# A change to a kernel

A Trainium2 kernel in raw Bass. Each change is traced through the code before it is run; then its result is given, and at the end why.

## The inputs

The reference program's inputs, by name, type and shape:

~~~text
x: float32 [2, 512, 128]
ctx_1024: float32 [2, 154, 128]
mask_BxS2_bk0: bool [2, 154]
mask_BxS_ik0: int32 [2, 512]
L0_xattn_Wq: float32 [32, 128]
L0_xattn_bq: float32 [32]
L0_xattn_Wk: float32 [32, 128]
L0_xattn_bk: float32 [32]
L0_xattn_Wo: float32 [128, 1024]
L0_xattn_bo: float32 [128]
L0_ffn_ln1_w: float32 [128]
L0_ffn_ln1_b: float32 [128]
L0_ffn_ln2_w: float32 [128]
L0_ffn_ln2_b: float32 [128]
L0_ffn_conv_w: float32 [128, 1, 3]
L0_ffn_attn_w: float32 [128, 384]
L0_ffn_proj_w: float32 [128, 128]
L0_ffn_router_w: float32 [128, 4]
L0_ffn_expert_wv: float32 [4, 128, 1024]
L0_ffn_expert_proj: float32 [4, 512, 128]
L1_xattn_Wq: float32 [128, 1024]
L1_xattn_Wkv: float32 [128, 2048]
L1_xattn_Wout: float32 [1024, 128]
L1_xattn_bout: float32 [128]
L1_ffn_Win: float32 [128, 64]
L1_ffn_bin_: float32 [64]
L1_ffn_W1: float32 [64, 16]
L1_ffn_b1: float32 [64, 16]
L1_ffn_W2: float32 [64, 16]
L1_ffn_b2: float32 [64]
L1_ffn_Wout: float32 [64, 128]
L1_ffn_bout: float32 [128]
~~~

## The kernel

This version passes the check below. Parts that the changes do not touch are left out, as marked.

~~~python
from contextlib import ExitStack
import numpy as np
import concourse.bass as bass
from concourse import mybir
F32 = mybir.dt.float32
BF16 = mybir.dt.bfloat16
I32 = mybir.dt.int32
U8 = mybir.dt.uint8
ALU = mybir.AluOpType
ACT = mybir.ActivationFunctionType
AX = mybir.AxisListType
P = 128
B, T, D = 2, 512, 128
QT = T // P
NT = B * QT
KEYS = 154
# ... lines 17 to 19 left out
HB, HDB = 16, 8
HC, HDC = 16, 64
GH = 8
BANK_HEADS = ((0, 3), (3, 6), (6, 8))
UW = GH * KEYS
# ... lines 25 to 30 stand in the diff
M1 = 64
ROWS = 96
SPLIT = 9 * HDB
# ... lines 34 to 40 stand in the diff
    def __call__(self, ins):
        ins.then_inc(self.sem, 1)
        self.n += 1
    def wait(self):
        self.eng.wait_ge(self.sem, self.n)
class Carve:
    def __init__(self, tensor):
        self.t, self.at = tensor, 0
    def f32(self, cols, rows=P):
        a = self.t[0:rows, self.at:self.at + cols]
        self.at += cols
        return a
    def bf16(self, cols, rows=P):
        return self.f32(cols // 2, rows).bitcast(BF16)
def program(nc, t_in, out):
    ctx = ExitStack()
    with ctx:
        def sb(name, shape, dt=F32):
            return ctx.enter_context(nc.sbuf_tensor(name, shape, dt))
        def sem(name):
            return ctx.enter_context(nc.semaphore(name))
        X = sb("X", [P, NT, D])
        U = sb("U", [P, NT, D])
        XN = sb("XN", [P, NT, D])
        XT = sb("XT", [P, B, T])
        HT = sb("HT", [P, B, T + 2])
        HC2 = sb("HC2", [P, B, T])
        vec = sb("vec", [P, V_N])
        rowv = sb("rowv", [P, R_N, D])
        cst = sb("cst", [P, 3, P])
# ... lines 71 to 74 left out
        onesb = sb("onesb", [P, P], BF16)
# ... lines 76 to 86 left out
        mB = sb("mB", [P, B, HB, QT])
        nmf = sb("nmf", [HB * QT, 3, P])
        nm3 = sb("nm3", [HB * QT, B, 3, P], BF16)
# ... lines 90 to 96 stand in the diff
        WW = sb("WW", [P, GH, D])
        win2 = sb("win2", [P, P])
        cbias = sb("cbias", [P, D])
# ... lines 100 to 118 left out
        BIGW = 22000
# ... lines 120 to 146 left out
        at = c.at
# ... lines 148 to 151 left out
        c.at = at
        PTb = c.f32(8 * T).rearrange("p (n q) -> p n q", n=8)
        assert c.at <= BIGW, c.at
        c = Carve(big)
        wv = c.f32(E * 2 * FF).rearrange("p (e n) -> p e n", e=E)
# ... lines 157 to 164 stand in the diff
        RJ = c.f32(GH * B * T).rearrange("p (j t) -> p j t", j=GH)
        inner = c.f32(2 * B * T).rearrange("p (r t) -> p r t", r=2)
# ... lines 167 to 172 stand in the diff
        F_LN = 26
        F_LATE = 32
# ... lines 175 to 186 left out
        PREC = list(prec_jobs())
# ... lines 188 to 195 left out
        zeroed = sem("zeroed")
        zeroedB = sem("zeroedB")
        zeroedC = sem("zeroedC")
        LNS = ("a", "u", "b", "m", "c", "d")
# ... lines 200 to 203 left out
        ln_T = {n: sem(f"ln_T_{n}") for n in LNS if n != "u"}
        preA_mm, preA_act, ktA_ready = sem("preA_mm"), sem("preA_act"), sem("ktA_ready")
        bqA_ready, bias8_mm = sem("bqA_ready"), sem("bias8_mm")
        kzA_ready, part8_ready, brow_ready, consts_ready = sem("kzA_ready"), sem("part8_ready"), sem("brow_ready"), sem("consts_ready")
# ... lines 208 to 226 left out
        m_ready = [sem(f"m_ready{b}") for b in range(B)]
        st_mm, st_exp, av_step, yg_ready = sem("st_mm"), sem("st_exp"), sem("av_step"), sem("yg_ready")
# ... lines 229 to 236 stand in the diff
            "s_in_mm", "s_in_ready", "relu_ready", "ffn_mm", "ffn_added"))
        stored = sem("stored")
        own_dve = sem("own_dve")
# ... lines 240 to 246 stand in the diff
        PART_PIECES = ((0, 1), (3, 4), (2,))
        LAST = 2
# ... lines 249 to 254 left out
        M_TURN = 32 + 2
        M_MERGE = 32+10
# ... lines 257 to 265 stand in the diff
            if m < M_MERGE:
                return [((0, 1), 2 * (m % 3), s_mm, s_max, m + 1)]
# ... lines 268 to 271 left out
        ident = cst[:, 0, :]
# ... lines 273 to 275 left out
        def _(sp):
# ... lines 277 to 280 left out
            sp.wait_ge(zeroed, 1)
            sp.dma_start(wqA[0:HA * HDA], i["A_Wq"]).then_inc(ld_wq, 16)
            sp.dma_start(cst[:], i["consts"]).then_inc(ld_cst, 16)
            sp.dma_start(mask_words, i["mask_keys"].to_broadcast([HA, B * KEYS // 4])).then_inc(ld_mask, 16)
            sp.dma_start(rowv[:], i["rows"].unsqueeze(0).to_broadcast([P, R_N, D])).then_inc(ld_rows, 16)
            sp.dma_start(maskx[:], i["mask_x"]).then_inc(ld_rows, 16)
            sp.wait_ge(zeroed, Z_EARLY)
# ... lines 288 to 294 left out
            sp.wait_ge(zeroed, Z_WOUT)
            for j in range(2):
                sp.dma_start(woutZ[64 * j:64 * j + 64, :, j, :],
                             i["C_Wout"].rearrange("(c j e) o -> j e c o", j=2, e=HDC)[j]).then_inc(ld_c, 16)
            sp.dma_start(aqkv[:], i["B_qkv"].rearrange("p (s n) -> p s n", s=5)).then_inc(ld_b, 16)
# ... lines 300 to 305 stand in the diff
            for b in range(B):
# ... lines 307 to 310 left out
                for a in range(3):
                    sp.dma_start(ks[b][24 * a:24 * a + 24, :, :],
                                 scr_qk[b, 1].rearrange("a (d h) t -> (a d) h t", h=HB)).then_inc(stack_ready[b], 16)
                    for j in range(3):
                        r = 24 * a + 8 * j
                        sp.dma_start(qs[b][r:r + 8, :, :],
                                     scr_qk[b, 0, a].rearrange("(d h) t -> d h t", h=HB)).then_inc(stack_ready[b], 16)
            for b in range(B):
# ... lines 319 to 322 left out
                sp.dma_start(qs[b][SPLIT:SPLIT + 3, :, :],
                             scr_m[b].rearrange("a (h t) -> a h t", h=HB)).then_inc(m_ready[b], 16)
# ... lines 325 to 330 stand in the diff
            sp.wait_ge(stored, 16 * len(PIECES))
        @block.gpsimd
        def _(pool):
            pool.memset(wqA, 0.0).then_inc(zeroed, 1)
            pool.memset(ctxT[:, :, KEYS:KPAD], 0.0).then_inc(zeroed, 1)
            pool.memset(KzA, 0.0).then_inc(zeroed, 1)
            pool.memset(minus_half[:], -0.5).then_inc(zeroed, 1)
            pool.memset(onesb[:], 1.0).then_inc(zeroed, 1)
            pool.memset(browb, 0.0).then_inc(zeroed, 1)
            for r in range(2):
                pool.memset(PN[r][:, GH * P:BLK * P], 0.0).then_inc(zeroed, 1)
            pool.wait_ge(zeroed, Z_EARLY)
            def ln_rsqrt(name, seqs=range(B), tiles=None):
                for b in seqs:
                    pool.wait_ge(ln_var[name], b + 1)
                    s = slice(*(tiles or (b * QT, b * QT + QT)))
                    pool.tensor_tensor(rstd[:, s], ve[:, s], minus_half[:, s], ALU.pow).then_inc(ln_rstd[name], 1)
            def unit_norms(st, between={}):
                for u in range(UNITS[st]):
                    if u in between:
                        between[u]()
                    pool.wait_ge(unit_rec[st], u + 1)
                    if u >= 2:
                        pool.wait_ge(unit_turned[st], u - 1)
                    r = urec[:, u % 3, :].unsqueeze(2)
                    pn = PN[u % 2]
                    pool.tensor_tensor(pn[:, 0:GH * P].rearrange("p (h k) -> p h k", h=GH),
                                       Pt[u % 3][:, :, 0:KM], r.to_broadcast([P, GH, KM]), ALU.mult).then_inc(unit_norm[st], 1)
                    pool.tensor_tensor(pn[:, GH * P:BLK * P].rearrange("p (h k) -> p h k", h=GH)[:, :, 0:KR],
# ... lines 360 to 365 stand in the diff
            unit_norms("A", {NT - 1: lambda: ln_rsqrt("u", (0,))})
            ln_rsqrt("b", (0,))
            ln_rsqrt("u", (1,))
# ... lines 369 to 395 left out
            pool.wait_ge(zeroedB, 6)
# ... lines 397 to 414 stand in the diff
        def _(dve):
            own = Own(dve, own_dve)
            tile = lambda n: slice(n, n + 1)
            def ln_stats(name, src, b, ready, tiles=None):
                ready()
                lo, hi = tiles or (b * QT, b * QT + QT)
                for n in range(lo, hi):
                    own(dve.bn_stats(stats[:, n, :], src[:, n, :]))
                own.wait()
                for n in range(lo, hi):
                    own(dve.bn_aggr(mv[:, n, :], stats[:, n, :]))
                own.wait()
                s = slice(lo, hi)
                dve.tensor_scalar(ve[:, s], mv[:, s, 1], EPS, None, ALU.add).then_inc(ln_var[name], 1)
            def ln_apply(name, src, dst, b, tiles=None):
                dve.wait_ge(ln_rstd[name], b + 1)
                for n in range(*(tiles or (b * QT, b * QT + QT))):
                    dve.tensor_scalar(dst[:, n, :], src[:, n, :], mv[:, n, 0:1], rstd[:, tile(n)],
                                      ALU.subtract, ALU.mult).then_inc(ln_norm[name], 1)
# ... lines 434 to 477 left out
            def keys_by_head(b):
                dve.tensor_tensor(KzA[0:HA * HDA, b], KTA[:, b:b + 1, :].to_broadcast([32, HA, KEYS]),
                                  vec[0:32, V_HM:V_HM + HA].unsqueeze(2).to_broadcast([32, HA, KEYS]),
                                  ALU.mult).then_inc(kzA_ready, 1)
# ... lines 482 to 484 left out
            own.wait()
            dve.wait_ge(bias8_mm, 1)
            own(dve.scalar_tensor_tensor(bias8, PS[0:HA, 1, 0:B * KEYS], 0.5, mrow, ALU.mult, ALU.add))
            own.wait()
            parts = part8.rearrange("p a b k -> p a (b k)")
            own(dve.tensor_copy(parts[:, 0], bias8))
            own.wait()
            own(dve.tensor_tensor(rest8, bias8, parts[:, 0], ALU.subtract))
            own.wait()
            own(dve.tensor_copy(parts[:, 1], rest8))
            own.wait()
            dve.tensor_tensor(parts[:, 2], rest8, parts[:, 1], ALU.subtract).then_inc(part8_ready, 1)
            def x_plus(b, row):
                s = slice(QT * b, QT * b + QT)
                own(dve.tensor_tensor(X[:, s, :], X[:, s, :], row.unsqueeze(1).to_broadcast([P, QT, D]), ALU.add))
                own.wait()
            def constants():
# ... lines 502 to 507 stand in the diff
                own(dve.tensor_scalar(rowbias[:], rowbias[:], -1.0, 1.0, ALU.mult, ALU.add))
                own.wait()
                own(dve.tensor_scalar(rowbias[:], rowbias[:], -MASK_NEG, None, ALU.mult))
            ln_apply("a", X, XN, 0)
# ... lines 512 to 514 left out
            def ln_u_stats(b):
                ln_stats("u", X, b, lambda: dve.wait_ge(tile_added["A"], QT * b + QT))
            def ln_b_stats(b):
                ln_apply("u", X, U, b)
                ln_stats("b", U, b, lambda: dve.wait_ge(ln_norm["u"], QT * b + QT))
            def convolve(b):
                dve.wait_ge(ln_T["b"], b + 1)
                dve.wait_ge(zeroed, Z_ALL)
# ... lines 523 to 525 left out
                own.wait()
                own(dve.scalar_tensor_tensor(o, h[:, 1:T + 1], vec[:, V_CONV + 1:V_CONV + 2], o, ALU.mult, ALU.add))
                own.wait()
# ... lines 529 to 587 left out
            def normalise_outputs(b):
                for qt in range(QT):
# ... lines 590 to 596 left out
                    dve.tensor_tensor(yn[:, qt].rearrange("p (h d) -> p h d", h=HB), yv[:, :, 0:HDB],
                                      rB[:, n % 2, :].unsqueeze(2).to_broadcast([P, HB, HDB]), ALU.mult).then_inc(y_norm, 1)
            def add_attention(b):
                dve.wait_ge(proj_mm, b + 1)
                s = slice(QT * b, QT * b + QT)
                dve.tensor_tensor(U[:, s, :], PS[:, 5, :].rearrange("p (t d) -> p t d", t=QT), U[:, s, :],
                                  ALU.add).then_inc(attn_added, 1)
            def x_plus_u(b):
                s = slice(QT * b, QT * b + QT)
                own(dve.tensor_tensor(X[:, s, :], X[:, s, :], U[:, s, :], ALU.add))
                own.wait()
            def route(b):
# ... lines 609 to 611 left out
                dve.tensor_copy(lg[:, 0, s], L).then_inc(routed, 1)
                dve.wait_ge(routed, b + 1)
                own(dve.tensor_reduce(mx[:, 0, s], lg[:, 0, s], AX.X, ALU.max))
                own.wait()
                own(dve.tensor_tensor(lg[:, 1, s], lg[:, 0, s], mx[:, 0, s].unsqueeze(2).to_broadcast([P, QT, E]), ALU.is_equal))
                own.wait()
                own(dve.tensor_tensor(lg[:, 2, s], lg[:, 1, s],
                                      rowv[:, R_RANK, 0:QT * E].rearrange("p (n e) -> p n e", e=E), ALU.mult))
# ... lines 620 to 627 stand in the diff
                    dve.tensor_scalar(WW[:, j, :], wout2[:], vec[:, V_W2 + j:V_W2 + j + 1], None, ALU.mult).then_inc(ww_ready, 1)
                dve.tensor_scalar(b2r[:], ones[0:M1, :], vec[0:M1, V_B2:V_B2 + 1], None, ALU.mult).then_inc(b2_ready, 1)
                dve.wait_ge(cb_mm, 1)
                dve.tensor_tensor(cbias[:], PS[:, LN_BANK, 0:D], rowv[:, R_BOUT2, :], ALU.add).then_inc(cb_ready, 1)
            def ln_m(b):
                ln_stats("m", U, b, lambda: dve.wait_ge(attn_added, b + 1))
# ... lines 634 to 654 stand in the diff
            for m in range(M_TURN, M_MERGE):
# ... lines 656 to 665 left out
            add_attention(0)
            ln_m(0)
# ... lines 668 to 698 stand in the diff
                x_plus(1, rowv[:, R_BOUT1, :])
            def ln_d_first():
                ln_apply("d", X, XN, 0)
                dve.wait_ge(ln_norm["d"], QT)
# ... lines 703 to 712 stand in the diff
                def part(i):
                    i.then_inc(inner_ready, 1)
                c = slice(PARTS[b][0] * P, PARTS[b][1] * P)
# ... lines 716 to 728 left out
            def add_last(b):
                for k in PART_PIECES[b]:
                    (lo, hi), bank = PIECES[k]
                    dve.wait_ge(ffn_mm, k + 1)
                    dve.tensor_tensor(X[:, lo:hi, :], PS[:, bank, 0:(hi - lo) * D].rearrange("p (t d) -> p t d", d=D),
                                      X[:, lo:hi, :], ALU.add).then_inc(ffn_added, 1)
            add_tile("C", NT - 2)
# ... lines 736 to 739 left out
            add_tile("C", NT - 1)
# ... lines 741 to 751 left out
        def _(act):
            def copy(dst, src, scale=1.0):
                return act.activation(dst, src, ACT.Copy, scale=scale)
            def ln_out(name, dst, w=None, bias=None, seqs=range(B)):
                for b in seqs:
# ... lines 757 to 759 left out
                    else:
                        act.activation(dst[:, b, :], PS[:, LN_BANK, :], ACT.Identity,
                                       scale=w, bias=bias).then_inc(ln_T[name], 1)
# ... lines 763 to 774 left out
            def copy_A(m0, m1):
                for m in range(m0, m1):
                    kind, b, k = PREA[m]
# ... lines 778 to 786 left out
            def copy_C(n0, n1):
                for n in range(n0, n1):
                    kind, i, _ = PREC[n]
# ... lines 790 to 805 left out
                    elif kind == "vr":
                        g, b = i
                        copy(vwCr[:, b, g, :], PS[:, bank, 0:D]).then_inc(preC_act, 1)
                    else:
                        copy(XN[:, QT * i:QT * i + QT, :].rearrange("p t d -> p (t d)"), PS[:, bank, :]).then_inc(preC_act, 1)
            x_t = t_in["x"].rearrange("b (t p) d -> p b t d", p=P)
            for b in range(B):
                act.dma_start(X[:, QT * b:QT * b + QT, :], x_t[:, b]).then_inc(ld_x[b], 16)
# ... lines 814 to 823 left out
            ln_out("b", HT[:, :, 2:T + 2], *ln1, seqs=(1,))
            copy_C(F_LN, len(PREC))
            act.wait_ge(scr_written[B - 1], 16)
            def turn_outputs(b):
# ... lines 828 to 833 stand in the diff
                act.wait_ge(st_mm, n + 1)
# ... lines 835 to 837 left out
                act.activation(PTb[:, slot:slot + 2, 0:w], PS[:, 2 * pair:2 * pair + 2, 0:w], ACT.Exp,
                               scale=float(HDB) ** -0.5).then_inc(st_exp, 1)
                if n == 2 * S_TAIL + 1:
# ... lines 841 to 855 stand in the diff
                copy(XT[:].rearrange("p b t -> p (b t)")[:, lo * P:hi * P], PS[:, LN_BANK, 0:(hi - lo) * P]).then_inc(ln_T["d"], 1)
            def inner_input(b):
                lo, hi = PARTS[b]
                act.wait_ge(s_in_mm, b + 1)
                act.activation(sT[:, lo * P:hi * P], PS[:, S_BANK[b], 0:(hi - lo) * P], ACT.Identity,
                               bias=vec[:, V_BIN:V_BIN + 1]).then_inc(s_in_ready, 1)
                act.wait_ge(s_in_ready, b + 1)
            def inner_units(b, js):
                c = slice(PARTS[b][0] * P, PARTS[b][1] * P)
                for j in js:
                    act.activation(RJ[:, j, c], sT[:, c], ACT.Relu, scale=vec[:, V_W1 + j:V_W1 + j + 1],
                                   bias=vec[:, V_B1 + j:V_B1 + j + 1]).then_inc(relu_ready, 1)
# ... lines 868 to 881 left out
        def _(pe):
            def mm(o, lhsT, rhs, start=True, stop=True):
                return pe.matmul(o, lhsT, rhs, start=start, stop=stop)
# ... lines 885 to 892 left out
            def units(st, kk, vwm, vwr, between={}):
                n_u, per = UNITS[st], PER[st]
                for u in range(n_u + 3):
                    if u < n_u:
# ... lines 897 to 900 left out
                        for k, (h0, h1) in enumerate(BANK_HEADS):
                            w = (h1 - h0) * KEYS
                            at = hg * UW + h0 * KEYS
# ... lines 904 to 927 left out
                    if 2 <= u <= n_u + 1:
# ... lines 929 to 931 left out
                            pe.wait_ge(unit_PT[st], v)
# ... lines 933 to 939 stand in the diff
                        i.then_inc(unit_turned[st], 1)
                    if u in between:
                        between[u]()
            def fold_A(m0, m1):
                for m in range(m0, m1):
                    kind, b, k = PREA[m]
# ... lines 946 to 962 left out
            def fold_C(n0, n1):
# ... lines 964 to 966 left out
                for n in range(n0, n1):
                    kind, i, _ = PREC[n]
# ... lines 969 to 1025 left out
            def queries_keys(b):
# ... lines 1027 to 1031 left out
                for s in range(4):
                    mm(PS[:, 3 + s, :], aqkv[:, s, :], HC2[:, b, :]).then_inc(qkv_mm, 1)
# ... lines 1034 to 1036 left out
            turn("b", XN, (1,))
            fold_C(F_LN, F_QKV[1])
            queries_keys(1)
# ... lines 1040 to 1046 stand in the diff
                    pe.wait_ge(m_split, b)
                pe.transpose(PS[0:HB * QT, 6, 0:P], mB[:, b].rearrange("p h t -> p (h t)"), ident).then_inc(m_turned, 1)
            def scores_for_maximum(m):
                b, n = divmod(m, 32)
# ... lines 1051 to 1110 left out
            def turn_normalised(b):
                pe.wait_ge(y_norm, QT * b + QT)
                if b:
                    pe.wait_ge(cb_ready, 1)
# ... lines 1115 to 1122 left out
            def logits(b):
                pe.wait_ge(ln_T["m"], b + 1)
                for t in range(QT):
# ... lines 1126 to 1131 stand in the diff
                    for pair in range(2):
                        outputs(s - 1, pair)
# ... lines 1134 to 1159 left out
                elif s == S_LN:
                    turn("m", XN, (0,))
                elif s == S_LN + 1:
# ... lines 1163 to 1210 stand in the diff
                if b:
                    pe.wait_ge(ln_T["d"], b)
# ... lines 1213 to 1216 left out
            def inner_input(b):
                lo, hi = PARTS[b]
                pe.wait_ge(ln_T["d"], b + 1)
                if b == 1:
                    pe.wait_ge(unit_shift["C"], 6 * NT)
                mm(PS[:, S_BANK[b], 0:(hi - lo) * P], win2[:],
                   XT[:].rearrange("p b t -> p (b t)")[:, lo * P:hi * P]).then_inc(s_in_mm, 1)
            def last_outputs(b):
                pe.wait_ge(inner_ready, (GH + 1) * (b + 1))
                for k in PART_PIECES[b]:
                    (lo, hi), bank = PIECES[k]
                    for t in range(lo, hi):
                        i = mm(PS[:, bank, (t - lo) * P:(t - lo) * P + P], inner[:, 0, t * P:t * P + P], wout2[:])
                    i.then_inc(ffn_mm, 1)
            def second_input():
# ... lines 1232 to 1238 stand in the diff
            inner_input(2)
            last_outputs(0)
# ... lines 1241 to 1259 left out
def _layout(a):
# ... lines 1261 to 1272 left out
    vec[0:32, V_BQ], vec[0:32, V_BK] = a["L0_xattn_bq"], a["L0_xattn_bk"]
    vec[0:32, V_HM:V_HM + HA] = np.repeat(np.eye(HA, dtype=f32), HDA, 0)
# ... lines 1275 to 1280 stand in the diff
    q, k, v = w[:, 0:D], w[:, D:2 * D], w[:, 2 * D:3 * D]
    qkv = np.concatenate([q[:, by_dim.ravel()], q[:, turned.ravel()], k[:, by_dim.ravel()], k[:, turned.ravel()], v], 1)
# ... lines 1283 to 1304 left out
~~~

## The check

Each version is built for the chip and then run in the instruction-level simulator with its race detector on. The run must end, and the outputs must be finite and agree with the reference within bounds. A version can fail by a data race, a semaphore race, a deadlock, NaN or inf, wrong values, a read of memory that it has not written, or a refusal by the build. The simulator fills memory that was never written with NaN and refuses most reads of bytes that still belong to an earlier tile.

## Change 1, to the kernel above

~~~diff
--- before.py
+++ after.py
@@ -25,6 +25,8 @@
 BLK = GH + GH // 4
 E, FF = 4, 512
 FC = FF // P
+SLOTS = QT + E - 1
+NS = B * SLOTS
 NEG = -1.0e30
 EPS = 1.0e-5
 MASK_NEG = 1.0e6
@@ -34,7 +36,8 @@
 (V_LN1W, V_LN1B, V_LN2W, V_LN2B, V_CONV, V_W1, V_B1, V_W2, V_BIN, V_B2, V_BQ, V_BK, V_HM) = (
     0, 1, 2, 3, 4, 7, 15, 23, 31, 32, 33, 34, 35)
 V_N = 43
-R_BO, R_BOUT1, R_BOUT2, R_RANK, R_N = 0, 1, 2, 3, 4
+R_BO, R_BOUT1, R_BOUT2, R_RANK, R_SUMS, R_N = 0, 1, 2, 3, 4, 5
+C_OVER, C_SLOT = 32, 64
 class Own:
     def __init__(self, eng, sem):
         self.eng, self.sem, self.n = eng, sem, 0
@@ -90,7 +93,18 @@
         rB = sb("rB", [P, 2, HB])
         lg = sb("lg", [P, 4, NT, E])
         mx = sb("mx", [P, 2, NT])
-        onehot = sb("onehot", [P, NT, E])
+        chosen = sb("chosen", [P, B, QT + 1, E], BF16)
+        beforeb = sb("beforeb", [P, P], BF16)
+        over = sb("over", [P, E, QT])
+        sums = sb("sums", [P, 2 * E, E * QT])
+        place = sb("place", [P, 2 * E])
+        rank = sb("rank", [P, 2, QT, E])
+        posf = sb("posf", [P, QT])
+        pos = sb("pos", [P, B, QT], I32)
+        past = sb("past", [P, SLOTS, E - 1])
+        slot_ef = sb("slot_ef", [P, SLOTS])
+        slot_e = sb("slot_e", [P, B, SLOTS], I32)
+        zrow = sb("zrow", [P, D])
         rw = sb("rw", [P, E])
         b2r = sb("b2r", [M1, P])
         wout2 = sb("wout2", [P, D])
@@ -157,8 +171,15 @@
         c.at = HB * T - E * FC * D
         pj = c.f32(E * FC * D).rearrange("p (e f d) -> p e f d", e=E, f=FC)
         c.at = HB * T
-        sg = c.f32(2 * T).rearrange("p (r t) -> p r t", r=2)
-        G = c.f32(2 * FC * T).rearrange("p (r f t) -> p r f t", r=2, f=FC)
+        sg = c.f32(2 * FF).rearrange("p (r f) -> p r f", r=2)
+        G = c.f32(2 * FF).rearrange("p (r f) -> p r f", r=2)
+        GT = c.f32(2 * FC * P).rearrange("p (r f t) -> p r f t", r=2, f=FC)
+        YS = c.f32(B * SLOTS * D).rearrange("p (b s d) -> p b s d", b=B, s=SLOTS)
+        assert c.at <= 2 * HB * T
+        c.at = 2 * HB * T + 8 * T
+        XS = c.f32(SLOTS * D).rearrange("p (s d) -> p s d", s=SLOTS)
+        assert c.at <= BIGW, c.at
+        XST = [HC2[:].rearrange("p b t -> p (b t)"), HT[:].rearrange("p b t -> p (b t)")]
         c = Carve(big)
         c.at = 3 * UW + 4 * BLK * P
         sT = c.f32(B * T)
@@ -167,6 +188,8 @@
         assert c.at <= BIGW, c.at
         PS = ctx.enter_context(nc.psum_tensor("PS", [P, 8, 512], F32))
         scr_qk = nc.dram_tensor("scr_qk", (B, 2, 3, P, T), BF16, kind="Internal").ap()
+        scr_x = [nc.dram_tensor(f"scr_x{b}", (SLOTS * P, D), F32, kind="Internal").ap() for b in range(B)]
+        scr_y = [nc.dram_tensor(f"scr_y{b}", (SLOTS * P, D), F32, kind="Internal").ap() for b in range(B)]
         scr_m = nc.dram_tensor("scr_m", (B, 3, HB * QT * P), BF16, kind="Internal").ap()
         F_UNIT = (3, 6, 9)
         F_QKV = (14,30)
@@ -229,8 +252,15 @@
         y_turned, y_norm, yT_mm, yT_ready, proj_mm, attn_added = (sem(n) for n in (
             "y_turned", "y_norm", "yT_mm", "yT_ready", "proj_mm", "attn_added"))
         logit_mm, routed = sem("logit_mm"), sem("routed")
-        gv_mm, gate_ready, g_ready, moe_mm, moe_added = (sem(n) for n in (
-            "gv_mm", "gate_ready", "g_ready", "moe_mm", "moe_added"))
+        chosen_ready, rank_mm, placed = sem("chosen_ready"), sem("rank_mm"), sem("placed")
+        slots_zeroed = sem("slots_zeroed")
+        scattered = [sem(f"scattered{b}") for b in range(B)]
+        slots_loaded = [sem(f"slots_loaded{b}") for b in range(B)]
+        slots_stored = [sem(f"slots_stored{b}") for b in range(B)]
+        gathered = [sem(f"gathered{b}") for b in range(B)]
+        slot_turned, slot_T = sem("slot_turned"), sem("slot_T")
+        hid_mm, gate_ready, g_ready, g_turned, gT_ready, moe_mm, y_ready, moe_added = (sem(n) for n in (
+            "hid_mm", "gate_ready", "g_ready", "g_turned", "gT_ready", "moe_mm", "y_ready", "moe_added"))
         cb_mm, cb_ready, b2_ready, inner_ready, ww_ready = (sem(n) for n in (
             "cb_mm", "cb_ready", "b2_ready", "inner_ready", "ww_ready"))
         s_in_mm, s_in_ready, relu_ready, ffn_mm, ffn_added = (sem(n) for n in (
@@ -240,7 +270,8 @@
         UNITS = {"A": NT, "C": 2 * NT}
         PER = {"A": 1, "C": 2}
         LN_BANK = 7
-        Z_EARLY, Z_WOUT, Z_ALL = 8, 9, 12
+        R_AT, R_COLS = 64, (QT + 1) * E
+        Z_EARLY, Z_WOUT, Z_SLOT, Z_ALL = 8, 9, 11, 14
         PARTS = ((0, QT), (QT, NT - 1), (NT - 1, NT))
         S_BANK = (7, 1, 0)
         PIECES = (((0, 2), 2), ((2, 4), 3), ((7, 8), 6), ((4, 6), 4), ((6, 7), 5))
@@ -257,9 +288,10 @@
         S_MAX = (64 - M_MERGE) // 2
         S_TAIL = 17
         S_LN = 21
-        K_LNM = 5
-        K_LNC = 5 * FC + 6
-        U_LNC, U_LND = 5, 2 * QT + 6
+        S_RANK, S_SLOT = 24, 29
+        SLOT_PARTS = ((0, QT), (QT, SLOTS))
+        N_YT, N_PROJ, N_LNM, N_LOGIT, N_RANK, N_LNC = 0, 1, 2, 3, 5, SLOTS + 4
+        U_LNC, U_LND = 7, 2 * QT + 6
         PREA = ([("kk", 0, k) for k in range(3)] + [("vw", 0, k) for k in range(2)] + [("kk", 1, k) for k in range(3)]
                 + [("vr", 0, 0)] + [("vw", 1, k) for k in range(2)] + [("vr", 1, 0)])
         def max_parts(m):
@@ -300,6 +332,10 @@
             sp.dma_start(cossin[:], i["cossin"]).then_inc(ld_b, 16)
             sp.dma_start(projw[:], i["B_proj"]).then_inc(ld_b, 16)
             sp.dma_start(rw[:], i["router"]).then_inc(ld_b, 16)
+            sp.wait_ge(zeroed, Z_SLOT)
+            for b in range(B):
+                sp.dma_start(scr_x[b].rearrange("(s p) d -> p s d", p=P),
+                             zrow[:].unsqueeze(1).to_broadcast([P, SLOTS, D])).then_inc(slots_zeroed, 16)
             for j in range(2):
                 sp.dma_start(win2[:, 64 * j:64 * j + 64], i["D_Win"]).then_inc(ld_d, 16)
                 sp.dma_start(wout2[64 * j:64 * j + 64, :], i["D_Wout"]).then_inc(ld_d, 16)
@@ -325,6 +361,14 @@
             sp.wait_ge(st_mm, 32)
             sp.dma_start(wv, i["wv"].rearrange("e p n -> p e n")).then_inc(ld_moe, 16)
             sp.dma_start(pj, i["pj"].rearrange("e (f p) d -> p e f d", p=P)).then_inc(ld_moe, 16)
+            for b in range(B):
+                sp.wait_ge(scattered[b], 16 * QT)
+                if b:
+                    sp.wait_ge(slot_turned, len(SLOT_PARTS) * b)
+                sp.dma_start(XS, scr_x[b].rearrange("(s p) d -> p s d", p=P)).then_inc(slots_loaded[b], 16)
+            for b in range(B):
+                sp.wait_ge(y_ready, SLOTS * (b + 1))
+                sp.dma_start(scr_y[b].rearrange("(s p) d -> p s d", p=P), YS[:, b]).then_inc(slots_stored[b], 16)
             for k, ((lo, hi), _) in enumerate(PIECES):
                 sp.wait_ge(ffn_added, k + 1)
                 sp.dma_start(out.rearrange("b (t p) d -> p (b t) d", p=P)[:, lo:hi, :], X[:, lo:hi, :]).then_inc(stored, 16)
@@ -360,6 +404,8 @@
                                        Pt[u % 3][:, :, KM:KEYS], r.to_broadcast([P, GH, KR]), ALU.mult).then_inc(unit_norm[st], 1)
             ln_rsqrt("a")
             pool.memset(woutZ, 0.0).then_inc(zeroed, 1)
+            pool.memset(zrow[:], 0.0).then_inc(zeroed, 1)
+            pool.memset(chosen[:], 0.0).then_inc(zeroed, 1)
             pool.memset(ones[:], 1.0).then_inc(zeroed, 1)
             pool.memset(HT[:, :, 0:2], 0.0).then_inc(zeroed, 1)
             pool.memset(kz, 0.0).then_inc(zeroed, 1)
@@ -397,18 +443,33 @@
             for b in range(B):
                 pool.tensor_copy(vaug[:, b, :, :, 0:HDB],
                                  XN[:, QT * b:QT * b + QT, :].rearrange("p t (h d) -> p t h d", h=HB)).then_inc(v_ready, 1)
-            ln_rsqrt("m")
+            def scatter(b):
+                pool.wait_ge(placed, b + 1)
+                pool.wait_ge(slots_zeroed, 16 * B)
+                for t in range(QT):
+                    pool.indirect_dma_start(scr_x[b], bass.IndirectOffsetOnAxis(ap=pos[:, b, t:t + 1], axis=0),
+                                            XN[:, QT * b + t, :], None).then_inc(scattered[b], 16)
+            def gather(b):
+                pool.wait_ge(slots_stored[b], 16)
+                for t in range(QT):
+                    pool.indirect_dma_start(XN[:, QT * b + t, :], None, scr_y[b],
+                                            bass.IndirectOffsetOnAxis(ap=pos[:, b, t:t + 1], axis=0)).then_inc(gathered[b], 16)
+            ln_rsqrt("m", (0,))
+            scatter(0)
+            ln_rsqrt("m", (1,))
+            scatter(1)
+            gather(0)
             ln_rsqrt("c", (0,))
             pool.wait_ge(ln_rstd["c"], 1)
-            pool.wait_ge(gv_mm, E * B * FC)
+            pool.wait_ge(hid_mm, NS)
             pool.memset(PN[0][:, GH * P:BLK * P], 0.0).then_inc(zeroedC, 1)
             def second_blocks():
                 pool.wait_ge(unit_norm["C"], 2)
-                pool.wait_ge(moe_mm, E * B)
+                pool.wait_ge(moe_mm, NS)
                 pool.memset(PN[1][:, GH * P:BLK * P], 0.0).then_inc(zeroedC, 1)
                 pool.wait_ge(zeroedC, 2)
             pool.wait_ge(zeroedC, 1)
-            unit_norms("C", {1: second_blocks, 2: lambda: ln_rsqrt("c", (1,)), 2 * QT + 3: lambda: ln_rsqrt("d", (0,))})
+            unit_norms("C", {1: second_blocks, 3: lambda: gather(1), 5: lambda: ln_rsqrt("c", (1,)), 2 * QT + 3: lambda: ln_rsqrt("d", (0,))})
             for part in range(1, len(PARTS)):
                 ln_rsqrt("d", (part,), PARTS[part])
         @block.vector
@@ -502,6 +563,7 @@
                 dve.wait_ge(ld_rows, 32)
                 for b in range(B):
                     x_plus(b, rowv[:, R_BO, :])
+                dve.tensor_scalar(beforeb[:], cst[:, 1, :], 0.0, None, ALU.is_lt).then_inc(consts_ready, 1)
                 dve.tensor_copy(cstb[:], cst[:]).then_inc(consts_ready, 1)
                 own(dve.tensor_copy(rowbias[:], maskx[:]))
                 own.wait()
@@ -620,8 +682,31 @@
                 own.wait()
                 own(dve.tensor_reduce(mx[:, 1, s], lg[:, 2, s], AX.X, ALU.max))
                 own.wait()
-                own(dve.tensor_tensor(onehot[:, s], lg[:, 2, s], mx[:, 1, s].unsqueeze(2).to_broadcast([P, QT, E]), ALU.is_equal))
-                own.wait()
+                dve.wait_ge(zeroed, Z_ALL)
+                dve.tensor_tensor(chosen[:, b, 0:QT], lg[:, 2, s], mx[:, 1, s].unsqueeze(2).to_broadcast([P, QT, E]),
+                                  ALU.is_equal).then_inc(chosen_ready, 1)
+            def place_rows(b):
+                dve.wait_ge(rank_mm, b + 1)
+                R = PS[:, 6, R_AT + b * R_COLS:R_AT + (b + 1) * R_COLS].rearrange("p (t e) -> p t e", e=E)
+                rows = rowv[:, R_RANK, C_OVER:C_OVER + E * QT].rearrange("p (e k) -> p e k", e=E)
+                own(dve.tensor_tensor(over[:], R[:, QT, :].unsqueeze(2).to_broadcast([P, E, QT]), rows, ALU.is_gt))
+                own.wait()
+                own(dve.tensor_tensor(sums[:], over[:].rearrange("p e k -> p (e k)").unsqueeze(1).to_broadcast([P, 2 * E, E * QT]),
+                                      rowv[:, R_SUMS, :].rearrange("p (r n) -> p r n", r=2 * E), ALU.mult))
+                own.wait()
+                own(dve.tensor_reduce(place[:], sums[:], AX.X, ALU.add))
+                own.wait()
+                own(dve.tensor_tensor(rank[:, 0], R[:, 0:QT, :], place[:, 0:E].unsqueeze(1).to_broadcast([P, QT, E]), ALU.add))
+                own(dve.tensor_tensor(past[:], place[:, E:2 * E - 1].unsqueeze(1).to_broadcast([P, SLOTS, E - 1]),
+                                      rowv[:, R_RANK, C_SLOT:C_SLOT + SLOTS * (E - 1)].rearrange("p (s e) -> p s e", e=E - 1), ALU.is_le))
+                own.wait()
+                own(dve.tensor_tensor(rank[:, 1], rank[:, 0], chosen[:, b, 0:QT], ALU.mult))
+                own(dve.tensor_reduce(slot_ef[:], past[:], AX.X, ALU.add))
+                own.wait()
+                own(dve.tensor_reduce(posf[:], rank[:, 1], AX.X, ALU.add))
+                own(dve.tensor_copy(slot_e[:, b], slot_ef[:]))
+                own.wait()
+                dve.tensor_copy(pos[:, b], posf[:]).then_inc(placed, 1)
             def fold_last():
                 dve.wait_ge(ld_d, 64)
                 for j in range(GH):
@@ -634,21 +719,19 @@
                 x_plus_u(b)
                 dve.wait_ge(v_ready, B)
                 ln_apply("m", U, XN, b)
-            def expert_gates(k):
-                n, f = divmod(k, FC)
-                if n >= 2 and f == 0:
-                    dve.wait_ge(moe_mm, n - 1)
-                dve.wait_ge(gate_ready, k + 1)
-                dve.tensor_tensor(G[:, n % 2, f, :], sg[:, k % 2, :], PS[:, 2 * (k % 2) + 1, :], ALU.mult).then_inc(g_ready, 1)
-            def add_expert(n):
-                b, e = divmod(n, E)
+            def gates(n):
+                dve.wait_ge(gate_ready, n + 1)
+                if n >= 2:
+                    dve.wait_ge(g_turned, n - 1)
+                dve.tensor_tensor(G[:, n % 2], sg[:, n % 2], PS[:, 2 * (n % 2) + 1, :], ALU.mult).then_inc(g_ready, 1)
+            def keep_slot(n):
+                b, i = divmod(n, SLOTS)
                 dve.wait_ge(moe_mm, n + 1)
-                if e:
-                    dve.wait_ge(moe_added, QT * n)
-                for t in range(QT):
-                    i = QT * b + t
-                    dve.scalar_tensor_tensor(X[:, i, :], PS[:, 4 + n % 2, t * P:t * P + P], onehot[:, i, e:e + 1],
-                                             X[:, i, :], ALU.mult, ALU.add).then_inc(moe_added, 1)
+                dve.tensor_copy(YS[:, b, i], PS[:, 5, 0:D]).then_inc(y_ready, 1)
+            def add_experts(b):
+                dve.wait_ge(gathered[b], 16 * QT)
+                s = slice(QT * b, QT * b + QT)
+                dve.tensor_tensor(X[:, s, :], X[:, s, :], XN[:, s, :], ALU.add).then_inc(moe_added, 1)
             for m in range(M_TURN):
                 maximum(m)
             split_maxima(0)
@@ -668,31 +751,31 @@
             copy_outputs(1, (0,))
             fold_last()
             route(0)
+            place_rows(0)
             copy_outputs(1, (1, 2, 3))
             normalise_outputs(1)
-            for k in range(2):
-                expert_gates(k)
-            add_attention(1)
-            for k in range(2, E * B * FC):
-                n, f = divmod(k, FC)
-                expert_gates(k)
-                if f == FC - 1 and 1 <= n < E * B - 1:
-                    add_expert(n - 1)
-                if k == 2:
+            for n in range(NS):
+                gates(n)
+                if n >= 2:
+                    keep_slot(n - 2)
+                if n == N_PROJ:
+                    add_attention(1)
                     ln_stats("m", U, 1, lambda: dve.wait_ge(attn_added, 2))
-                elif k == 3:
                     x_plus_u(1)
                     ln_apply("m", U, XN, 1)
-                elif k == FC + 3:
+                elif n == N_LOGIT:
                     route(1)
-                elif k == 5 * FC:
-                    ln_stats("c", X, 0, lambda: dve.wait_ge(moe_added, QT * E))
-                elif k == 5 * FC + 3:
+                elif n == N_RANK:
+                    place_rows(1)
+                elif n == N_LNC:
+                    add_experts(0)
+                    ln_stats("c", X, 0, lambda: dve.wait_ge(moe_added, 1))
                     ln_apply("c", X, XN, 0)
                     dve.wait_ge(ln_norm["c"], QT)
                     x_plus(0, rowv[:, R_BOUT1, :])
             def ln_c_stats():
-                ln_stats("c", X, 1, lambda: dve.wait_ge(moe_added, QT * E * B))
+                add_experts(1)
+                ln_stats("c", X, 1, lambda: dve.wait_ge(moe_added, B))
             def ln_c_second():
                 ln_apply("c", X, XN, 1)
                 dve.wait_ge(ln_norm["c"], NT)
@@ -703,10 +786,10 @@
                 dve.wait_ge(cb_ready, 1)
                 x_plus(0, cbias[:])
             units("C", lambda u: rowbias[:, tile(u // 2)], {
-                0: lambda: add_expert(E * B - 2),
-                1: lambda: add_expert(E * B - 1),
-                2: ln_c_stats,
-                3: ln_c_second,
+                0: lambda: keep_slot(NS - 2),
+                1: lambda: keep_slot(NS - 1),
+                4: ln_c_stats,
+                5: ln_c_second,
                 2 * QT + 3: lambda: ln_stats("d", X, 0, lambda: dve.wait_ge(tile_added["C"], QT)),
                 2 * QT + 5: ln_d_first})
             def sum_inner(b, js):
@@ -828,6 +911,16 @@
                 act.wait_ge(yT_mm, b + 1)
                 copy(yT[:].rearrange("p t q -> p (t q)"), PS[:, LN_BANK, :]).then_inc(yT_ready, 1)
             ln2 = (vec[:, V_LN2W:V_LN2W + 1], vec[:, V_LN2B:V_LN2B + 1])
+            def slots_out(b, part):
+                lo, hi = SLOT_PARTS[part]
+                act.wait_ge(slot_turned, len(SLOT_PARTS) * b + part + 1)
+                act.activation(XST[b][:, lo * P:hi * P], PS[:, LN_BANK, 0:(hi - lo) * P], ACT.Identity,
+                               scale=ln2[0], bias=ln2[1]).then_inc(slot_T, 1)
+            def copy_gates(n):
+                act.wait_ge(g_turned, n + 1)
+                if n >= 2:
+                    act.wait_ge(moe_mm, n - 1)
+                copy(GT[:, n % 2].rearrange("p f t -> p (f t)"), PS[:, 4, :]).then_inc(gT_ready, 1)
             for n in range(B * 4 * QT * 2):
                 s, pair = divmod(n, 2)
                 w = T - P * (s % QT)
@@ -841,15 +934,26 @@
                     turn_outputs(0)
                 if n == 2 * S_LN + 1:
                     ln_out("m", XT, *ln2, seqs=(0,))
-            for k in range(E * B * FC):
-                act.wait_ge(gv_mm, k + 1)
-                act.activation(sg[:, k % 2, :], PS[:, 2 * (k % 2), :], ACT.Silu).then_inc(gate_ready, 1)
-                if k == 1:
+                for part in range(len(SLOT_PARTS)):
+                    if n == 2 * (S_SLOT + part) + 1:
+                        slots_out(0, part)
+            for n in range(NS):
+                act.wait_ge(hid_mm, n + 1)
+                if n >= 2:
+                    act.wait_ge(g_ready, n - 1)
+                act.activation(sg[:, n % 2], PS[:, 2 * (n % 2), :], ACT.Silu).then_inc(gate_ready, 1)
+                if n >= 1:
+                    copy_gates(n - 1)
+                if n == N_YT:
                     turn_outputs(1)
-                elif k == K_LNM:
+                elif n == N_LNM:
                     ln_out("m", XT, *ln2, seqs=(1,))
-                elif k == K_LNC:
+                elif n == SLOTS - 1:
+                    for part in range(len(SLOT_PARTS)):
+                        slots_out(1, part)
+                elif n == N_LNC + 1:
                     ln_out("c", XT, seqs=(0,))
+            copy_gates(NS - 1)
             def ln_d_out(b):
                 lo, hi = PARTS[b]
                 act.wait_ge(ln_turned["d"], b + 1)
@@ -933,7 +1037,8 @@
                         elif st == "A":
                             pe.wait_ge(preA_act, len(PREA))
                         else:
-                            pe.wait_ge(moe_added, E * NT)
+                            pe.wait_ge(gT_ready, NS)
+                            pe.wait_ge(y_ready, NS)
                         for k in range(BLK):
                             i = pe.transpose(PS[:, 3 + k // 4, (k % 4) * P:(k % 4) * P + P],
                                              PN[v % 2][:, k * P:k * P + P], ident)
@@ -1040,7 +1145,7 @@
             fold_C(F_QKV[1], F_LATE)
             pe.wait_ge(preC_act, sum(j[2] for j in PREC[:F_LATE]))
             pe.wait_ge(qk_ready, B)
-            pe.wait_ge(consts_ready, 1)
+            pe.wait_ge(consts_ready, 2)
             def turn_maxima(b):
                 pe.wait_ge(*((s1_max, 2 * (64 - M_MERGE)) if b else (s_max, 32)))
                 if b:
@@ -1126,6 +1231,30 @@
                     n = QT * b + t
                     i = mm(PS[:, 6, n * E:n * E + E], XT[:, b, t * P:t * P + P], rw[:])
                 i.then_inc(logit_mm, 1)
+            def rank_rows(b):
+                pe.wait_ge(chosen_ready, b + 1)
+                R = PS[:, 6, R_AT + b * R_COLS:R_AT + (b + 1) * R_COLS].rearrange("p (t e) -> p t e", e=E)
+                mm(R, beforeb[:], chosen[:, b], stop=False)
+                for t in range(QT):
+                    i = mm(R[:, t + 1:, :], onesb[:], chosen[:, b, t:t + 1, :].to_broadcast([P, QT - t, E]),
+                           start=False, stop=t == QT - 1)
+                i.then_inc(rank_mm, 1)
+            def turn_slots(b, part):
+                lo, hi = SLOT_PARTS[part]
+                if part == 0:
+                    pe.wait_ge(slots_loaded[b], 16)
+                    pe.wait_ge(cb_ready, 1)
+                    pe.wait_ge(ln_T["m"], b + 1)
+                else:
+                    pe.wait_ge(slot_T, len(SLOT_PARTS) * b + part)
+                for t in range(lo, hi):
+                    i = pe.transpose(PS[:, LN_BANK, (t - lo) * P:(t - lo) * P + P], XS[:, t, :], ident)
+                i.then_inc(slot_turned, 1)
+            slot_of = []
+            def load_slots(b):
+                pe.wait_ge(placed, b + 1)
+                for t in range(SLOTS):
+                    slot_of.append(pe.value_load(slot_e[0:1, b, t:t + 1], min_val=0, max_val=E - 1))
             for s in range(2 * 16):
                 b, step = divmod(s, 16)
                 if s == 16:
@@ -1163,48 +1292,71 @@
                     logits(0)
                     pe.wait_ge(b2_ready, 1)
                     mm(PS[:, LN_BANK, 0:D], b2r[:], wout2[0:M1, :]).then_inc(cb_mm, 1)
+                elif s == S_RANK:
+                    rank_rows(0)
+                for part in range(len(SLOT_PARTS)):
+                    if s == S_SLOT + part:
+                        turn_slots(0, part)
             for pair in range(2):
                 outputs(31, pair)
             turn_outputs(1, range(QT - 1))
-            def hidden(k):
-                n, f = divmod(k, FC)
-                b, e = divmod(n, E)
-                if k == 0:
+            wv_flat = wv.rearrange("p e n -> p (e n)")
+            pj_flat = pj.rearrange("p e f d -> p (e f d)")
+            def hidden(n):
+                b, i = divmod(n, SLOTS)
+                if n == 0:
                     pe.wait_ge(ld_moe, 32)
-                if k >= 2:
-                    pe.wait_ge(g_ready, k - 1)
-                if k == E * FC:
-                    pe.wait_ge(ln_T["m"], B)
-                mm(PS[:, 2 * (k % 2), :], wv[:, e, f * P:f * P + P], XT[:, b, :])
-                mm(PS[:, 2 * (k % 2) + 1, :], wv[:, e, FF + f * P:FF + f * P + P], XT[:, b, :]).then_inc(gv_mm, 1)
+                if i == 0:
+                    pe.wait_ge(slot_T, len(SLOT_PARTS) * (b + 1))
+                if n >= 2:
+                    pe.wait_ge(g_ready, n - 1)
+                x = XST[b][:, i * P:i * P + P]
+                mm(PS[:, 2 * (n % 2), :], x, wv_flat[:, bass.ds(slot_of[n] * (2 * FF), FF)])
+                mm(PS[:, 2 * (n % 2) + 1, :], x, wv_flat[:, bass.ds(slot_of[n] * (2 * FF) + FF, FF)]).then_inc(hid_mm, 1)
+            def turn_gates(n):
+                pe.wait_ge(g_ready, n + 1)
+                if n >= 1:
+                    pe.wait_ge(gT_ready, n)
+                for f in range(FC):
+                    i = pe.transpose(PS[:, 4, f * P:f * P + P], G[:, n % 2, f * P:f * P + P], ident)
+                i.then_inc(g_turned, 1)
             def project(n):
-                pe.wait_ge(g_ready, FC * n + FC)
+                pe.wait_ge(gT_ready, n + 1)
+                if n >= 1:
+                    pe.wait_ge(y_ready, n)
+                else:
+                    pe.wait_ge(attn_added, B)
+                for f in range(FC):
+                    i = mm(PS[:, 5, 0:D], GT[:, n % 2, f, :], pj_flat[:, bass.ds(slot_of[n] * (FC * D) + f * D, D)],
+                           start=f == 0, stop=f == FC - 1)
+                i.then_inc(moe_mm, 1)
+            load_slots(0)
+            for n in range(NS):
+                hidden(n)
+                if n >= 1:
+                    turn_gates(n - 1)
                 if n >= 2:
-                    pe.wait_ge(moe_added, QT * (n - 1))
-                if n == 1:
-                    pe.wait_ge(attn_added, B)
-                for t in range(QT):
-                    for f in range(FC):
-                        i = mm(PS[:, 4 + n % 2, t * P:t * P + P], G[:, n % 2, f, t * P:t * P + P],
-                               pj[:, n % E, f, :], start=f == 0, stop=f == FC - 1)
-                i.then_inc(moe_mm, 1)
-            for k in range(E * B * FC):
-                hidden(k)
-                n, f = divmod(k, FC)
-                if k == 1:
+                    project(n - 2)
+                if n == N_YT:
                     turn_outputs(1, (QT - 1,))
                     turn_normalised(1)
-                elif k == 2:
+                elif n == N_PROJ:
                     project_outputs(1)
-                elif k == K_LNM:
+                elif n == N_LNM:
                     turn("m", XN, (1,))
-                elif k == K_LNM + 2:
+                elif n == N_LOGIT:
                     logits(1)
-                elif k == K_LNC:
+                elif n == N_RANK:
+                    rank_rows(1)
+                elif n == SLOTS - 1:
+                    for part in range(len(SLOT_PARTS)):
+                        turn_slots(1, part)
+                    load_slots(1)
+                elif n == N_LNC + 1:
                     turn("c", XN, (0,))
-                if f == 1 and 1 <= n < E * B - 1:
-                    project(n - 1)
-            pe.wait_ge(g_ready, E * B * FC)
+            def last_gates():
+                turn_gates(NS - 1)
+                project(NS - 2)
             def turn_d(b):
                 lo, hi = PARTS[b]
                 pe.wait_ge(ln_norm["d"], hi)
@@ -1232,7 +1384,7 @@
                 turn_d(1)
                 inner_input(1)
             units("C", kkC, vwCm, vwCr, {
-                0: lambda: project(E * B - 2), 1: lambda: project(E * B - 1),
+                0: last_gates, 1: lambda: project(NS - 1),
                 U_LNC: lambda: turn("c", XN, (1,)), U_LND: lambda: turn_d(0),
                 2 * NT - 1: lambda: inner_input(0), 2 * NT + 1: second_input})
             turn_d(2)
@@ -1275,6 +1427,10 @@
     rows = np.zeros((R_N, D), f32)
     rows[R_BO], rows[R_BOUT1], rows[R_BOUT2] = a["L0_xattn_bo"], a["L1_xattn_bout"], a["L1_ffn_bout"]
     rows[R_RANK, 0:NT * E] = np.tile(np.arange(E, 0, -1), NT)
+    rows[R_RANK, C_OVER:C_OVER + E * QT] = np.tile(P * np.arange(QT), E)
+    rows[R_RANK, C_SLOT:C_SLOT + SLOTS * (E - 1)] = np.repeat(np.arange(SLOTS), E - 1)
+    e = np.arange(E)
+    rows[R_SUMS] = np.concatenate([np.repeat(P * (e[None, :] < e[:, None]), QT, 1), np.repeat(e[None, :] <= e[:, None], QT, 1)]).ravel()
     w = a["L0_ffn_attn_w"]
     by_dim = np.arange(HB * HDB).reshape(HB, HDB).T
     turned = np.roll(by_dim, -(HDB // 2), axis=0)
~~~

### Trace

1. The diff in order.
 - Constants: SLOTS = 4+4-1 = 7, NS = 14; R_SUMS, C_OVER, C_SLOT.
 - `onehot` gives way to `chosen`, `beforeb`, `over`, `sums`, `place`, `rank`, `pos`, `slot_e` and `zrow`.
 - `big` is recarved: sg, G, GT, YS, XS; XST reuses HC2 and HT; DRAM gains scr_x and scr_y.
 - New semaphores; Z_SLOT 11, Z_ALL 14; new schedule numbers.
 - SP: zero scr_x, load XS, store YS.
 - Pool: two memsets, `scatter`, `gather`, waits on hid_mm and moe_mm at NS.
 - DVE: `beforeb`, `route`, `place_rows`, `gates`, `keep_slot`, `add_experts`.
 - ACT: `slots_out`, `copy_gates`, Silu per slot.
 - PE: units wait on gT_ready and y_ready; consts_ready 2; `rank_rows`, `turn_slots`, `load_slots`, `hidden`, `turn_gates`, `project`; the wait `pe.wait_ge(g_ready, E * B * FC)` is removed before units("C").
 - Layout: three row tables.

2. Counts of `zeroed`. wqA, ctxT, KzA, minus_half, onesb, browb and two PN make 8; woutZ 9, zrow 10, chosen 11, ones 12, HT 13, kz 14. Z_WOUT, Z_SLOT and Z_ALL agree. SP reads zrow after 11, so its bytes are written.

3. Space in `big`. sg starts at 8192; sg, G and GT take 1024 columns each, YS 1792, so the end is 13056 ≤ 16384. XS spans 20480 to 21376, under 22000. HC2 flattens to 1024 columns and HT to 1028, against 896 needed.

4. Are the slot numbers right? `over` is count > 128k for k = 0..3, whose sum is the ceiling of count/128. R_SUMS has 8 rows of 16 = 128 = D. Its first four rows give 128 times the blocks of earlier experts, the others cumulative ends. Three ends compared with `is_le` against s give the expert, 0..3. The sum of four ceilings over 512 rows is at most 7. `rank_rows` adds each earlier tile's total to rows t+1..4, and `chosen[:, b, 4]` is zeroed, so row 4 is the total. The arithmetic closes. The sign of `cst[:, 1]`, on which `beforeb` depends, is in left-out lines.

5. PSUM bits in bank 6. The first matmul of `rank_rows` starts the group over all 20 columns and the rest accumulate. By the Trainium skill's PSUM page, a starting matmul clears bits but not data, so finished logits survive. R occupies columns 64..103, logits 0..31. `logits(1)` follows `load_slots(0)`, which waits placed 1, so DVE has finished `place_rows(0)`'s reads of the bank.

6. Scatter and gather. `scatter(b)` waits placed and slots_zeroed 32; the eight scatters use unique rows. SP loads XS after scattered[b] reaches 64, and for b=1 after slot_turned 2. `gather(0)` follows slots_stored[0], which follows y_ready 7, so XN has already been scattered. Padding rows hold zeros. `slot_e` is written before an `own.wait()` that precedes `placed`, so `value_load` reads finished bytes.

7. Could the slot loop deadlock? At n=1, DVE waits proj_mm 2; PE issues it after `turn_gates(0)`, which needs g_ready 1, already given. At n=5, `rank_rows(1)` feeds `place_rows(1)`, then scatter(1), which Pool runs before `gather(0)`. At n=6, PE waits slots_loaded[1]; SP issues that before waiting y_ready 7. At n=11, DVE waits gathered[0], with YS 0..6 finished by n=8. At n=12, `turn("c")` follows. In units, project(13) at u=1 gives keep_slot(13), then gather(1) on Pool at u=3, and DVE consumes it at u=4. No cycle appears.

8. Buffer reuse inside the loop. `hidden(n)` uses banks 2*(n%2) and 2*(n%2)+1 and waits g_ready n-1, so slot n-2 has been read by both ACT and DVE: gates(n-2) itself waited gate_ready. Bank 4 is guarded by gT_ready n, bank 5 by y_ready n; sg waits g_ready, G waits g_turned, GT waits moe_mm. All close for n = 2, 7 and 13.

9. The removed wait: who now protects the last slots' banks 0..3 when units("C") begins? The last trip, n=13, is hidden(13) into banks 2 and 3, turn_gates(12), which waits g_ready 13, and project(11), which waits gT_ready 12 and y_ready 11. Slot 12's banks 0 and 1 are free through g_ready 13. Slot 13's bank 2 is read by ACT in `act.activation(sg[:, n % 2], PS[:, 2 * (n % 2), :], ACT.Silu)`, and bank 3 by DVE in gates(13). Both are known finished only at g_ready 14.

10. PE waits g_ready 14 in `turn_gates(NS - 1)`, called from `0: last_gates`. In `units`, the line `if u in between: between[u]()` stands after the `if u < n_u:` block, so unit 0's scores are issued before it. BANK_HEADS gives three banks per unit. The transposes take banks 3..5 and LN takes 7; `unit_shift["C"] >= 6 * NT` = 48 = 3*16 releases S_BANK 1 and 0. Scores therefore sit in banks 0, 1 and 2, so unit 0 writes bank 2.

11. Is there another order between Silu(13) and that write? Unit 0 needs the turned "c" rows, so ln_T["c"] ≥ 1 is the plausible wait. ACT raises it at n == N_LNC + 1 = 12, one trip before Silu(13), so it does not cover it. gT_ready NS is first waited at u=1, in `project(NS - 1)`, and y_ready NS at u=2. preC waits are far older. The four lines 897 to 900 are left out; nothing printed shows a g_ready or gate_ready wait there, and the old code placed that wait outside `units`.

12. Bank 3 is safe: its transposes start at u=2, after the gT_ready wait. Bank 2 is the open one. The skill's PSUM page says TensorE writing and ScalarE reading one bank × quadrant together is a collision the hardware does not arbitrate.

13. Remaining places. `beforeb` and `cstb` both raise consts_ready, and the printed waiter asks for 2. Overlays of Pt and PN on wv and pj wait for hid_mm and moe_mm at NS. Whether 14 live register values fit is not settled by the Trainium skill.

14. Weighing. The arithmetic, counts and cycle checks close. What stands open is unit 0's matmul into bank 2 against ACT's Silu of slot 13, left unordered by the removed g_ready wait. It is present on every schedule unless an unprinted line closes it. The forecast is a data race in PSUM; register pressure in the build is a lesser possibility.

Verdict before the run: it fails with a data race (chance of passing: 27 in 100).

### Result

The version failed with a data race.

~~~text
PsumBankConflict: PSUM bank conflict (core 0): Activation READ(PS) and the earlier PE WRITE(PS) both use PSUM bank 2, partitions 0-31, and nothing orders them: the earlier instruction is PE instruction #1214 and engine Activation is only synchronized with PE instructions through #1203.
Prior Instruction I-4457 :  PE Matmult out=[dt.float32@PS_set+1024:[[4096, 128], [1, 308]]] in=[dt.float32@kkC_set+924:[[4928, 128], [1, 308]], dt.float32@XT_set:[[1024, 128], [1, 128]]] start_tensor_calc=True stop_tensor_calc=True tile_size=(128, 128) tile_position=(0, 0)  update:S[scores_mm_C]++1
Current Instruction I-2021 : ACT Activation wait:S[g_ready]>=12 out=[dt.float32@big_set+8704:[[22000, 128], [1, 512]]] in=[dt.float32@PS_set+1024:[[4096, 128], [1, 512]], 0, 1, 0] func=ActivationFunctionType.Silu  update:S[gate_ready]++1
~~~

## Trying a fix

Step 10 of the trace found this. The earlier PE matmul, 308 wide at PS+1024 from kkC+924, is unit 0's heads 6 and 7 in bank 2; the current Activation, waiting `g_ready` 12, is Silu(13). PE must wait `g_ready` NS before `units("C")`.

~~~diff
--- before.py
+++ after.py
@@ -1355,4 +1355,5 @@
                 elif n == N_LNC + 1:
                     turn("c", XN, (0,))
+            pe.wait_ge(g_ready, NS)
             def last_gates():
                 turn_gates(NS - 1)
~~~

`g_ready` 14 follows gates(13), which waited for Silu(13), so banks 2 and 3 are both read before unit 0. The wait closes no cycle: gates(13) needs hid_mm 14 and g_turned 12, and keep_slot(10) before it needs project(10), all issued earlier in PE's loop. The main remaining risk is a second fault in the C units, where gather(1) and the moved layer norms had not been reached, or in left-out lines. Chance of passing: 76 in 100.

The patched version passed the check.

The run confirms that the wait orders Silu(13) before unit 0's scores and that no later fault stops this check; the patched version was not run on a chip. The patch cures the fault. It orders more than this race needs: unit 0's scores into banks 0 and 1, free at `g_ready` 13, now wait too. A wait on `gate_ready` 14 before the third bank's scores inside `units` should also do, since of slot 13's hidden values only ACT reads those in bank 2; that version was not run.

## Why change 1 failed

The rule is that PE may overwrite a PSUM bank × quadrant only once it is ordered after the other engines' earlier accesses there, here by a wait that covers the last reader. Before the change, `pe.wait_ge(g_ready, E * B * FC)` stood between the expert loop and `units("C", ...)` and supplied that order for every hidden bank.

A chip would be exposed to the same race. The Trainium skill's PSUM page states that a TensorE write and a ScalarE read on one bank × quadrant at the same time raise an error, and that the colliding read mostly gets wrong data. Even without overlap, Silu could read scores in place of the hidden values.

The trace in hindsight. The forecast was right. Steps 9 to 11 decided it, and they hold.

Step 11 rested on left-out lines in `units`; the message confirms that no order stood there. Step 4 left the sign of `cst[:, 1]` open; the patched version, which has the same line, shows that it does no harm in this check, though either strict triangle would give unique ranks. It also settles step 13's doubt about the 14 register values, as far as build and simulator go. They are not all still to be used at one time: `load_slots(1)` comes after `project(4)`, so by the printed code at most nine are. Step 13's claim about `Pt` rested on unprinted layout and waits.

To carry over. When a rewrite removes a wait between a pipelined loop and the next user of its PSUM banks, check which count the producer holds after the last trip, and whether the replacement wait inside the next phase is issued before or after that phase's first write to each bank that the held count does not cover.
